# A change to a kernel

A Trainium2 kernel in raw Bass. Each change is traced through the code before it is run; then its result is given, and at the end why.

## The inputs

From the reference program:

~~~python
kernel_name = 'mk_adaln_d2_jaxref_r8_0a7223'
~~~

The reference program's inputs, by name, type and shape:

~~~text
L0_attn_x: float32 [4, 512, 256]
L0_attn_Wq: float32 [256, 256]
L0_attn_Wkv: float32 [32, 256]
L0_attn_Wo: float32 [256, 256]
L0_ffn_router_weight: float32 [64, 256]
L0_ffn_router_bias: float32 [64]
L0_ffn_expert_bias: float32 [64, 256]
L0_c: float32 [4, 256]
L0_wmod: float32 [256, 1536]
L1_attn_Wq: float32 [2048, 256]
L1_attn_Wk: float32 [2048, 256]
L1_attn_Wv: float32 [2048, 256]
L1_attn_Wo: float32 [256, 2048]
L1_attn_gq: float32 [128]
L1_attn_gk: float32 [128]
L1_ffn_lut: float32 [16]
L1_ffn_gate_idx: int32 [688, 256]
L1_ffn_up_idx: int32 [688, 256]
L1_ffn_down_idx: int32 [256, 688]
L1_c: float32 [4, 256]
L1_wmod: float32 [256, 1536]
~~~

## The kernel

This version passes the check below. Parts that the changes do not touch are left out, as marked.

~~~python
from contextlib import ExitStack
import concourse.bass as bass
from concourse import mybir
F32 = mybir.dt.float32
F32R = mybir.dt.float32r
BF16 = mybir.dt.bfloat16
I32 = mybir.dt.int32
ALU = mybir.AluOpType
ACT = mybir.ActivationFunctionType
AX = mybir.AxisListType
P = 128
NB = 4
SEQ = 512
QT = SEQ // P
D = 256
KT = D // P
NH = 16
HD0 = 16
HD1 = 128
HG = 4
NG = NH // HG
ITEMS = HG * QT
ITEMS0 = NH * QT
NE = 64
TOPK = 8
INTER = 688
MT = -(-INTER // P)
LAST = INTER - (MT - 1) * P
LUT = 16
NMOD = 6
SA, CA, GA, SB, CB, GB = range(NMOD)
LATER_MODS = ((0, 1), (0, 2), (1, 0), (1, 1), (1, 2))
NEWTON = 3
NORM_PARTS = 11 + NEWTON
EPS = 1e-5
NEG = -1e30
Q_SLOT = (0, 0, 0, 1, 1, 2)
K_SLOT = (0, 1, 2, 0, 1, 0)
SLOTS = len(Q_SLOT)
SHIFT = SLOTS * HD0
TURN = 29
VALUE = TURN + 2
AFTER = VALUE + 2
VW = 32
LAG1 = 3
SCORE_BANKS = (3, 4, 2)
class Chain:
    def __init__(self, eng, sem):
        self.eng, self.sem, self.base, self.n = eng, sem, 0, 0
    def begin(self, base):
        self.base, self.n = base, 0
    def mark(self, ins):
        self.n += 1
        ins.then_inc(self.sem, 1)
    def wait(self):
        self.eng.wait_ge(self.sem, self.base + self.n)
    def step(self, ins):
        self.mark(ins)
        self.wait()
def rsqrt_seed(dve, ch, y, t, v):
    ch.step(dve.tensor_scalar(t.bitcast(I32), v.bitcast(I32), 1, None, ALU.arith_shift_right))
    ch.mark(dve.tensor_scalar(y.bitcast(I32), t.bitcast(I32), -1.0, float(0x5F3759DF), ALU.mult, ALU.add))
def rsqrt_newton(dve, ch, y, t, v):
    ch.wait()
    ch.step(dve.tensor_tensor(t, y, y, ALU.mult))
    ch.step(dve.scalar_tensor_tensor(out=t, in0=t, scalar=-0.5, in1=v, op0=ALU.mult, op1=ALU.mult))
    ch.mark(dve.scalar_tensor_tensor(out=y, in0=t, scalar=1.5, in1=y, op0=ALU.add, op1=ALU.mult))
def at_step(n, lag, b, new, old):
    if n >= lag:
        return (n - lag, b) if new else (None, None)
    return (n - lag + ITEMS0, b - 1) if old else (None, None)
def f32(ap):
    return ap.bitcast(F32)
def build(nc, a, out):
    x_v = a["x"].rearrange("b (t p) d -> p (b t) d", p=P)
    out_v = out.rearrange("b (t p) d -> p (b t) d", p=P)
    q_parts = nc.dram_tensor("q_parts", (3, D, NB * SEQ), BF16).ap()
    h1_saved = nc.dram_tensor("h1_saved", (NB, P, 2 * KT * SEQ), F32).ap()
    wffn_saved = nc.dram_tensor("wffn_saved", (P, 2 * KT * INTER + MT * D), F32).ap()
    with ExitStack() as top:
        sems = {}
        def sem(name):
            if name not in sems:
                sems[name] = top.enter_context(nc.semaphore(name))
            return sems[name]
        def sb(stack, name, shape, dt=F32):
            return stack.enter_context(nc.sbuf_tensor(name, shape, dt))
        bank = [top.enter_context(nc.psum_tensor(f"bank{i}", [P, 512], F32)) for i in range(8)]
        x = sb(top, "x", [P, NB * QT, D])
        mod1 = sb(top, "mod1", [P, NB, NMOD, D])
        identf = sb(top, "identf", [P, P])
        identb = sb(top, "identb", [P, P], BF16)
        maskb = sb(top, "maskb", [P, P], BF16)
        maskT = sb(top, "maskT", [P, P], BF16)
        pad = sb(top, "pad", [P, 96])
        hN = sb(top, "hN", [P, QT, D])
        hH = sb(top, "hH", [P, KT, SEQ], F32R)
        hL = sb(top, "hL", [P, KT, SEQ], F32R)
        gqk = sb(top, "gqk", [P, 3])
        stats = sb(top, "stats", [P, QT, 6])
        mv = sb(top, "mv", [P, QT, 2])
        sm = sb(top, "sm", [P, 4, 2 * ITEMS])
        negmax = sb(top, "negmax", [P, ITEMS0])
        sums = sb(top, "sums", [P, ITEMS0])
        rsum = sb(top, "rsum", [P, ITEMS0])
        probs = sb(top, "probs", [P, 4, SEQ])
        ytmp = sb(top, "ytmp", [P, 2, D])
        s0 = ExitStack()
        wmod = sb(s0, "wmod", [P, 2, KT, NMOD * D])
        qhi = sb(s0, "qhi", [P, 2, SEQ], BF16)
        qmi = sb(s0, "qmi", [P, 2, SEQ], BF16)
        qlo = sb(s0, "qlo", [P, 2, SEQ], BF16)
        cB = sb(s0, "cB", [P, 2, KT, 1, P])
        qst = sb(s0, "qst", [P, NH * SEQ], BF16)
        mod = [sb(s0, "mod0", [P, NB, NMOD, D]), mod1]
        cT = sb(s0, "cT", [P, 2, KT, NB])
        sc = sb(s0, "sc", [P, 2, KT, NB])
        ones = sb(s0, "ones", [P, P])
        cB0 = sb(s0, "cB0", [P, KT, NB, P])
        W0N = D + P + HD0 + D + NE
        w0 = sb(s0, "w0", [P, KT, W0N])
        w0H = sb(s0, "w0H", [P, KT, W0N], F32R)
        w0L = sb(s0, "w0L", [P, KT, W0N], F32R)
        WQ, WK, WV, WO, WR = (slice(o, o + n) for o, n in
                              ((0, D), (D, P), (D + P, HD0), (D + P + HD0, D), (2 * D + P + HD0, NE)))
        ebias = sb(s0, "ebias", [NE, D])
        rbias = sb(s0, "rbias", [P, NE])
        kmask = sb(s0, "kmask", [P, 4 + QT])
        nmp = sb(s0, "nmp", [P, HG, P], BF16)
        nmr = sb(s0, "nmr", [P, HG, QT])
        q32 = probs[:, 0:KT, :]
        sgn = hN[:, 0:2, :]
        kst = sb(s0, "kst", [P, NB * SEQ], BF16)
        v0 = sb(s0, "v0", [P, NB * QT, HD0])
        vS = sb(s0, "vS", [P, QT, VW])
        rsum0_t = sb(s0, "rsum0_t", [P, QT, HG, 1])
        oRaw = sb(s0, "oRaw", [P, SEQ])
        oTok = sb(s0, "oTok", [P, QT, D])
        oH0 = sb(s0, "oH0", [P, KT, SEQ], F32R)
        oL0 = sb(s0, "oL0", [P, KT, SEQ], F32R)
        lg = sb(s0, "lg", [P, QT, NE])
        ex = sb(s0, "ex", [P, QT, NE])
        rest = sb(s0, "rest", [P, QT, NE])
        top8 = sb(s0, "top8", [P, QT, TOPK])
        rsm = sb(s0, "rsm", [P, 4, QT])
        wT = sb(s0, "wT", [NE, SEQ])
        lut = sb(s0, "lut", [P, LUT])
        idx = sb(s0, "idx", [P, MT * D], I32)
        wf = sb(s0, "wf", [P, MT * D])
        wft = sb(s0, "wft", [P, MT * D])
        hH2, hL2 = (w[:, 0:KT * SEQ].bitcast(F32R).rearrange("p (k t) -> p k t", k=KT) for w in (wf, wft))
        s0.close()
        s1 = ExitStack()
        wgH = sb(s1, "wgH", [P, 3 * KT, HG * HD1], F32R)
        wgL = sb(s1, "wgL", [P, 3 * KT, HG * HD1], F32R)
        woH = sb(s1, "woH", [P, HG, D], F32R)
        woL = sb(s1, "woL", [P, HG, D], F32R)
        wo = sb(s1, "wo", [P, HG, D])
        wg = sb(s1, "wg", [P, 3 * KT, HG * HD1])
        qk = sb(s1, "qk", [P, QT, 2, HG * HD1])
        qkst = sb(s1, "qkst", [P, QT * 2 * HG, 6])
        qT = sb(s1, "qT", [P, HG, SEQ])
        kT = sb(s1, "kT", [P, HG, SEQ])
        v1 = sb(s1, "v1", [P, QT, HG * HD1])
        pT1 = sb(s1, "pT1", [P, 2, QT * (QT + 1) // 2 * P])
        oH1 = sb(s1, "oH1", [P, HG, SEQ], F32R)
        oL1 = sb(s1, "oL1", [P, HG, SEQ], F32R)
        wguH = sb(s1, "wguH", [P, 2, KT, MT * P], F32R)
        wdH = sb(s1, "wdH", [P, MT, D], F32R)
        wdL = sb(s1, "wdL", [P, MT, D], F32R)
        wraw = sb(s1, "wraw", [P, max(INTER, MT * D // 2)])
        s1.close()
        s2 = ExitStack()
        sg = sb(s2, "sg", [P, 2, SEQ])
        hf = sb(s2, "hf", [P, 2, SEQ])
        hmH = sb(s2, "hmH", [P, MT, SEQ], F32R)
        hmL = sb(s2, "hmL", [P, MT, SEQ], F32R)
        sb(s2, "as_wo", [P, HG, D])
        wguL = sb(s2, "wguL", [P, 2, KT, MT * P], F32R)
        s2.close()
        def xb(b, t, n=1):
            return x[:, bass.ds(b * QT + t, n), :]
        def modb(l, b, c):
            return mod[l][:, bass.ds(b, 1), c, :]
        def mm3(pe, o, wH, wL, mH, mL, start, stop):
            pe.matmul(o, wL, mH, start=start, stop=False)
            pe.matmul(o, wH, mL, start=False, stop=False)
            return pe.matmul(o, wH, mH, start=False, stop=stop)
        class Norm:
            def __init__(self, name, layer, c, s):
                self.layer, self.c, self.s = layer, c, s
                self.h, self.tp, self.hi, self.lo = (sem(f"{name}_{w}") for w in ("h", "tp", "hi", "lo"))
            def dve(self, dve, ch, b, r):
                for part in range(NORM_PARTS):
                    self.dve_part(part, dve, ch, b, r)
            def dve_part(self, part, dve, ch, b, r, high=hH, low=hL):
                m, s = modb(self.layer, b, self.c), modb(self.layer, b, self.s)
                v, t, y = sm[:, 0, 0:QT], sm[:, 1, 0:QT], sm[:, 2, 0:QT]
                half = lambda i: slice(i * QT // 2, (i + 1) * QT // 2)
                if part < 2:
                    vector_carrier(dve)
                    for i in range(QT)[half(part)]:
                        last = dve.bn_stats(stats[:, i, :], xb(b, i))
                    ch.mark(last)
# ... lines 205 to 222 left out
                elif part < 8 + NEWTON:
                    ch.wait()
                    h = hN[:, half(part - 6 - NEWTON), :]
                    ch.mark(dve.tensor_tensor(h, h, m.to_broadcast([P, QT // 2, D]), ALU.mult))
                elif part < 10 + NEWTON:
                    ch.wait()
                    h = hN[:, half(part - 8 - NEWTON), :]
                    ins = dve.tensor_tensor(h, h, s.to_broadcast([P, QT // 2, D]), ALU.add)
                    ins.then_inc(self.h, 1)
                else:
                    for k in range(KT):
                        dve.wait_ge(self.hi, r * KT + k + 1)
                        dve.tensor_tensor(low[:, k, :], bank[6 + k][:, :], f32(high[:, k, :]),
                                          ALU.subtract).then_inc(self.lo, 1)
            def act(self, act, r, free, high=hH):
                free()
                for k in range(KT):
                    act.wait_ge(self.tp, r * KT + k + 1)
                    act.activation(high[:, k, :], bank[6 + k][:, :], ACT.Copy).then_inc(self.hi, 1)
            def pe(self, pe, r):
                pe.wait_ge(self.h, (r + 1) * 2)
                for k in range(KT):
                    for t in range(QT):
                        last = pe.transpose(bank[6 + k][:, t * P:(t + 1) * P], hN[:, t, k * P:(k + 1) * P],
                                            identf[:, :])
                    last.then_inc(self.tp, 1)
            def wait_ready(self, pe, r):
                pe.wait_ge(self.lo, (r + 1) * KT)
        norm_a0 = Norm("norm_a0", 0, CA, SA)
        norm_f0 = Norm("norm_f0", 0, CB, SB)
        norm_a1 = Norm("norm_a1", 1, CA, SA)
        norm_f1 = Norm("norm_f1", 1, CB, SB)
        loaded_c, loaded_w0, loaded_x, loaded_idx, loaded_misc = map(
            sem, ("loaded_c", "loaded_w0", "loaded_x", "loaded_idx", "loaded_misc"))
        loaded_m0, loaded_m, loaded_x0, consts, q_hi, k_hi = map(
            sem, ("loaded_m0", "loaded_m", "loaded_x0", "consts", "q_hi", "k_hi"))
# ... lines 259 to 264 left out
        q_loaded = [sem(f"q_loaded{g}") for g in range(NG)]
        s0_pe, max0, nm_split, nm_pe, nm_ready, st_pe, exp0, pv0, v_moved, o_copied, o_turned, oev0 = map(
            sem, ("scores0", "max0", "negmax_split", "negmax_turned", "negmax_ready", "scoresT0", "exp0", "pv0",
                  "v_moved", "o_copied", "o_turned", "o0_ready"))
        ot_pe, ot_hi, ot_lo, y0_pe = map(sem, ("oT_pe", "oT_hi", "oT_lo", "y0_pe"))
        r_pe, r_nmax, r_exp, r_w, r_tp, r_wT, r_y = map(
            sem, ("route_pe", "route_max", "route_exp", "route_w", "route_tp", "route_wT", "route_y"))
        h1_stored = sem("h1_stored")
        gat, gat_dma = sem("gathered"), sem("gathered_dma")
        w1_loaded, w1_hi, w1_lo, h1_loaded, gqk_ready = map(
            sem, ("w1_loaded", "w1_hi", "w1_lo", "h1_loaded", "gqk_ready"))
# ... lines 276 to 287 left out
        def vector_carrier(dve):
            dve.memset(pad[:, carriers[0]:carriers[0] + 1], 0.0)
            carriers[0] += 1
        def tensor_carrier(pe, o):
            pe.matmul(o, identb[:, :], identb[:, :], start=True, stop=True)
        block = top.enter_context(nc.Block())
        @block.sync
        def _(sp):
# ... lines 296 to 298 left out
            sp.dma_start(x[:, 0:QT, :], x_v[:, 0:QT, :]).then_inc(loaded_x0, 16)
            for name, cols in (("wq0", WQ), ("wk0", WK), ("wv0", WV), ("wo0", WO), ("wr", WR)):
                sp.dma_start(w0[:, :, cols], a[name].rearrange("(k p) n -> p k n", p=P)).then_inc(loaded_w0, 16)
            sp.dma_start(x[:, QT:, :], x_v[:, QT:, :]).then_inc(loaded_x, 16)
            sp.dma_start(wmod[:, 0, :, 2 * D:], wm[0][:, :, 2 * D:]).then_inc(loaded_m, 16)
# ... lines 304 to 306 left out
            sp.dma_start(ebias[:, :], a["ebias"]).then_inc(loaded_misc, 16)
            sp.dma_start(rbias[:, :], a["rbias"].to_broadcast([P, NE])).then_inc(loaded_misc, 16)
            with sp.Fori(0, NB) as b:
                for m in range(KT):
                    sp.wait_ge(q_split, (b * KT + m + 1) * 2)
                    for i, part in enumerate((qhi, qmi, qlo)):
                        sp.dma_start(q_parts[i, m * P:(m + 1) * P, bass.ds(b * SEQ, SEQ)],
                                     part[:, m, :]).then_inc(q_stored, 16)
            sp.wait_ge(k_read, NB)
            sp.wait_ge(q_stored, NB * KT * 3 * 16)
            def load_q(b, g):
                for s, part in enumerate(Q_SLOT):
                    sp.dma_start(qst[s * HD0:(s + 1) * HD0, g * HG * SEQ:(g + 1) * HG * SEQ].rearrange("d (h t) -> d h t", h=HG),
                                 q_parts[part].rearrange("(h d) t -> d h t", d=HD0)[:, g * HG:(g + 1) * HG, bass.ds(b * SEQ, SEQ)]
                                 ).then_inc(q_loaded[g], 16)
            for g in range(NG):
                load_q(0, g)
            with sp.Fori(1, NB) as b:
                for g in range(NG):
                    sp.wait_ge(st_pe, (b - 1) * ITEMS0 + (g + 1) * ITEMS)
                    load_q(b, g)
            def load_w1(g):
                sp.dma_start(wg[:, :, :], a["wqkv"][g].rearrange("p (k n) -> p k n", k=3 * KT)).then_inc(w1_loaded, 16)
                sp.dma_start(wo[:, :, :], a["wo1"][g].rearrange("(h p) n -> p h n", p=P)).then_inc(w1_loaded, 16)
            def load_h1(b):
                sp.dma_start(f32(hH[:, :, :]).rearrange("p k t -> p (k t)"), h1_saved[b, :, 0:KT * SEQ]).then_inc(h1_loaded, 16)
                sp.dma_start(f32(hL[:, :, :]).rearrange("p k t -> p (k t)"), h1_saved[b, :, KT * SEQ:]).then_inc(h1_loaded, 16)
            sp.wait_ge(st_pe, NB * ITEMS0)
            load_w1(0)
            sp.wait_ge(r_pe, NB)
            sp.wait_ge(h1_stored, (NB - 1) * 32)
            load_h1(0)
            sp.wait_ge(h1_stored, NB * 32)
            def load_later_h1(g):
                with sp.Fori(1, NB) as b:
                    sp.wait_ge(p1_pe, (g * NB + b) * 3 * QT)
                    load_h1(b)
            with sp.Fori(0, NG - 1) as g:
                load_later_h1(g)
                sp.wait_ge(w1_lo, (g + 1) * (3 * KT + HG))
                load_w1(g + 1)
                sp.wait_ge(p1_pe, (g + 1) * NB * 3 * QT)
                load_h1(0)
            load_later_h1(NG - 1)
            with sp.Fori(0, NB) as b:
                for t2 in range(2):
                    sp.wait_ge(x2_add, b * 2 + t2 + 1)
                    sp.dma_start(out_v[:, bass.ds(b * QT + 2 * t2, 2), :], xb(b, 2 * t2, 2)).then_inc(stored, 16)
            sp.wait_ge(stored, NB * 2 * 16)
        @block.gpsimd
        def _(pool):
            pool.memset(identf[:, :], 0.0).then_inc(consts, 1)
            pool.memset(ones[:, :], 0.0).then_inc(consts, 1)
            pool.wait_ge(consts, 2)
            pool.affine_select(out=identf[:, :], in_=identf[:, :], compare_op=ALU.not_equal, fill=1.0, base=0,
                               pattern=[[-1, P]], channel_multiplier=1).then_inc(consts, 1)
            pool.affine_select(out=maskb[:, :], in_=ones[:, :], compare_op=ALU.is_ge, fill=NEG, base=0,
                               pattern=[[-1, P]], channel_multiplier=1).then_inc(consts, 1)
            pool.affine_select(out=maskT[:, :], in_=ones[:, :], compare_op=ALU.is_ge, fill=NEG, base=0,
                               pattern=[[1, P]], channel_multiplier=-1).then_inc(consts, 1)
            pool.memset(nmp[:, :, :], 0.0).then_inc(consts, 1)
            pool.wait_ge(consts, 6)
            pool.tensor_copy(identb[:, :], identf[:, :]).then_inc(consts, 1)
            pool.memset(vS[:, :, :], 1.0).then_inc(consts, 1)
            pool.memset(ones[:, :], 1.0).then_inc(consts, 1)
            n = [0]
            def link(ins):
                n[0] += 1
                ins.then_inc(gat, 1)
                pool.wait_ge(gat, n[0])
            pool.dma_start(lut[:, :], a["lut"].to_broadcast([P, LUT])).then_inc(loaded_idx, 16)
            jobs = [(a[f"idx_{w}"].rearrange("(k p) n -> p k n", p=P), P, 0, KT * INTER, n * KT * INTER)
                    for n, w in enumerate(("gate", "up"))]
            jobs += [(a["idx_down"][0:(MT - 1) * P, :].rearrange("(m p) n -> p m n", p=P), P, 0, (MT - 1) * D,
                      2 * KT * INTER),
                     (a["idx_down"][(MT - 1) * P:, :], LAST, (MT - 1) * D, D, 2 * KT * INTER + (MT - 1) * D)]
            link(pool.memset(wf[:, :], 0.0))
            for i, (src, rows, o, cols, at) in enumerate(jobs):
                part = idx[0:rows, o:o + cols]
                if len(src.shape) == 3:
                    part = part.rearrange("p (k n) -> p k n", k=src.shape[1])
                pool.dma_start(part, src).then_inc(loaded_idx, 16)
                pool.wait_ge(loaded_idx, (i + 2) * 16)
                if i:
                    pool.wait_ge(gat_dma, i * 16)
                if i == 3:
                    link(pool.memset(wf[:, o:o + cols], 0.0))
                part, acc, tmp = idx[0:rows, o:o + cols], wf[0:rows, o:o + cols], wft[0:rows, o:o + cols]
                for j in range(LUT):
                    link(pool.tensor_scalar(tmp if j else acc, part, float(j), lut[0:rows, j:j + 1],
                                            ALU.is_equal, ALU.mult))
                    if j:
                        link(pool.tensor_tensor(acc, acc, tmp, ALU.add))
                pool.dma_start(wffn_saved[:, at:at + cols], wf[:, o:o + cols]).then_inc(gat_dma, 16)
            pool.wait_ge(h1_stored, NB * 32)
            pool.wait_ge(gat_dma, 4 * 16)
            pool.memset(f32(wguH[:, :, :, INTER:]), 0.0).then_inc(f_zero, 1)
            pool.wait_ge(w1_lo, NG * (3 * KT + HG))
            pool.memset(f32(wguL[:, :, :, INTER:]), 0.0).then_inc(f_zero, 1)
            strips = [((w * KT + k) * INTER, wguH[:, w, k, 0:INTER], wguL[:, w, k, 0:INTER])
                      for w in range(2) for k in range(KT)]
            strips += [(2 * KT * INTER + j * (MT * D // 2), wdH[:, j * MT // 2:(j + 1) * MT // 2, :],
                        wdL[:, j * MT // 2:(j + 1) * MT // 2, :]) for j in range(2)]
            for i, (at, hi, lo) in enumerate(strips):
                cols = INTER if i < 2 * KT else MT * D // 2
                raw = wraw[:, 0:cols]
                if i >= 2 * KT:
                    raw = raw.rearrange("p (m n) -> p m n", n=D)
                if i:
                    pool.wait_ge(f_lo, i)
                pool.dma_start(wraw[:, 0:cols], wffn_saved[:, at:at + cols]).then_inc(f_loaded, 16)
                pool.wait_ge(f_loaded, (i + 1) * 16)
                pool.tensor_copy(hi, raw).then_inc(f_hi, 1)
                pool.wait_ge(f_hi, i + 1)
                pool.tensor_tensor(lo, raw, f32(hi), ALU.subtract).then_inc(f_lo, 1)
        @block.scalar
        def _(act):
            act.wait_ge(loaded_c, 16)
            act.activation(sc[:, :, :, :], cT[:, :, :, :], ACT.Silu).then_inc(silu_c, 1)
            def copy_mod(u, o, l, b, c):
                act.wait_ge(mod_pe, u + 1)
                for j in range(2):
                    last = act.activation(mod[l][:, b, 2 * c + j, :], o[:, j * D:(j + 1) * D], ACT.Copy,
                                          bias=1.0 if 2 * c + j in (CA, CB) else 0.0)
                last.then_inc(mod_done, 1)
            for b in range(NB):
                copy_mod(b, bank[4 + b % 2], 0, b, 0)
            act.wait_ge(loaded_w0, 5 * 16)
            act.activation(w0H[:, :, :], w0[:, :, :], ACT.Copy).then_inc(w0_hi, 1)
            def qkv0(b, following):
                for m in range(KT):
                    act.wait_ge(qkv_pe, b * (KT + 2) + m + 1)
# ... lines 439 to 442 left out
                    act.activation(qhi[:, m, :], q32[:, m, :], ACT.Copy).then_inc(q_hi, 1)
                act.wait_ge(qkv_pe, b * (KT + 2) + KT + 1)
                act.wait_ge(k_read, b)
                act.activation(qst[:, 0:SEQ], bank[2][:, :], ACT.Copy).then_inc(k_hi, 1)
                act.wait_ge(qkv_pe, (b + 1) * (KT + 2))
                act.activation(v0[:, bass.ds(b * QT, QT), :], bank[3][:, 0:QT * HD0].rearrange("p (t d) -> p t d", d=HD0),
                               ACT.Copy).then_inc(v_read, 1)
                if following is not None:
                    norm_a0.act(act, following, lambda: act.wait_ge(qkv_pe, following * (KT + 2)))
                for j, (l, c) in enumerate(LATER_MODS):
                    copy_mod(NB + b * len(LATER_MODS) + j, bank[4 + j % 2], l, b, c)
            norm_a0.act(act, 0, lambda: None)
            with act.Fori(0, NB - 1) as b:
                qkv0(b, b + 1)
            qkv0(NB - 1, None)
            def after0(n, b, last):
                if n == 31 and last:
                    act.wait_ge(q_stored, NB * KT * 3 * 16)
                    split_w1(0)
                if n in (3, 4):
                    k = n - 3
                    act.wait_ge(ot_pe, b * KT + k + 1)
                    act.wait_ge(y0_pe, b * 2)
                    act.activation(oH0[:, k, :], bank[6 + k][:, :], ACT.Copy).then_inc(ot_hi, 1)
                elif n == 25:
                    norm_f0.act(act, b, lambda: act.wait_ge(h1_stored, b * 32))
                elif n == 30:
                    act.wait_ge(r_nmax, b + 1)
                    for t in range(QT):
                        act.activation(ex[:, t, :], lg[:, t, :], ACT.Exp, bias=rsm[:, 0, t:t + 1],
                                       accum_out=rsm[:, 1, t:t + 1]).then_inc(r_exp, 1)
                elif n == 38:
                    act.wait_ge(r_tp, b + 1)
                    act.activation(wT[:, :], bank[7][0:NE, :], ACT.Copy).then_inc(r_wT, 1)
                elif n == 60:
                    if last:
                        norm_a1.act(act, b, lambda: act.wait_ge(gat_dma, 4 * 16), hH2)
                    else:
                        norm_a1.act(act, b, lambda: act.wait_ge(r_pe, b + 1))
                elif n == 62:
                    act.wait_ge(norm_a1.lo, (b + 1) * KT)
                    high, low = (hH2, hL2) if last else (hH, hL)
                    act.dma_start(h1_saved[b, :, 0:KT * SEQ], f32(high[:, :, :]).rearrange("p k t -> p (k t)")).then_inc(h1_stored, 16)
                    act.dma_start(h1_saved[b, :, KT * SEQ:], f32(low[:, :, :]).rearrange("p k t -> p (k t)")).then_inc(h1_stored, 16)
            def split_w1(g):
                act.wait_ge(w1_loaded, (g + 1) * 32)
                act.wait_ge(p1_pe, g * NB * 3 * QT)
                for c in range(3 * KT):
                    act.activation(wgH[:, c, :], wg[:, c, :], ACT.Copy).then_inc(w1_hi, 1)
                act.wait_ge(y1_pe, g * NB * 2)
                for c in range(HG):
                    act.activation(woH[:, c, :], wo[:, c, :], ACT.Copy).then_inc(w1_hi, 1)
            def steps0(b, scores=False, values=False, after=False, end=False):
                for n in range(ITEMS0):
                    i, batch = at_step(n, TURN, b, scores, values)
                    if i is not None:
                        w = SEQ - i % QT * P
                        act.wait_ge(st_pe, batch * ITEMS0 + i + 1)
                        act.wait_ge(pv0, batch * ITEMS0 + max(i - 3, 0))
                        act.activation(probs[:, i % 4, 0:w], bank[2 + i % 2][:, 0:w], ACT.Exp).then_inc(exp0, 1)
                    for t in range(QT):
                        i, batch = at_step(n, 4 + t, b, scores, values)
                        if i is not None and i % ITEMS == ITEMS - 1:
                            g = i // ITEMS
                            act.wait_ge(nm_pe, batch * NG + g + 1)
                            to = qst[SHIFT:P, g * HG * SEQ:(g + 1) * HG * SEQ].rearrange("p (h t q) -> p h t q", h=HG, t=QT)
                            act.activation(to[:, :, t, :], bank[4][SHIFT:P, :].rearrange("p (h q) -> p h q", h=HG),
                                           ACT.Copy, scale=kmask[SHIFT:P, 4 + t:5 + t]).then_inc(nm_ready, 1)
                    i, batch = at_step(n, VALUE, b, scores, values)
                    if i == 0:
                        act.wait_ge(pv0, batch * ITEMS0)
                        act.activation(vS[:, :, 0:HD0], v0[:, bass.ds(batch * QT, QT), :], ACT.Copy).then_inc(v_moved, 1)
                    i, batch = at_step(n, VALUE + 1, b, scores, values)
                    if i is not None and i % ITEMS == ITEMS - 1:
                        act.wait_ge(pv0, batch * ITEMS0 + i + 1)
                        act.wait_ge(o_turned, batch * NG + i // ITEMS)
                        act.activation(oRaw[:, :], bank[5][:, :], ACT.Copy).then_inc(o_copied, 1)
# ... lines 520 to 533 left out
            def rounds1(g):
                with act.Fori(0, NB) as b:
# ... lines 536 to 538 left out
                    for u in range(3 * QT):
                        act.wait_ge(p1_pe, it * 3 * QT + u + 1)
                        dst = qk[:, u // 2, u % 2, :] if u < 2 * QT else v1[:, u - 2 * QT, :]
                        act.activation(dst, bank[u % 3][:, :], ACT.Copy).then_inc(p1_act, 1)
                    for u in range(2 * QT):
# ... lines 544 to 546 left out
                        act.activation(dst, bank[u % 3][:, :].rearrange("p (h t) -> p h t", h=HG), ACT.Copy,
                                       scale=1.0 if u % 2 else gqk[:, 2:3]).then_inc(tr_act, 1)
                    for s in range(ITEMS + LAG1 + 2):
                        i = s - LAG1
                        if 0 <= i < ITEMS:
                            h, t = i // QT, i % QT
                            act.wait_ge(t1_pe, it * ITEMS + i + 1)
                            act.wait_ge(pv1, it * HG + max(h - 1, 0))
                            at = t * (t + 1) // 2 * P
                            act.activation(pT1[:, h % 2, at:at + (t + 1) * P], bank[5 + i % 2][:, 0:(t + 1) * P],
                                           ACT.Copy).then_inc(ev1, 1)
                        if s < ITEMS:
# ... lines 559 to 574 left out
            def swiglu(b, following):
                for m in range(MT):
                    act.wait_ge(gu_pe, b * MT + m + 1)
                    act.wait_ge(f_h, b * MT + max(m - 1, 0))
                    act.activation(sg[:, m % 2, :], bank[2 * (m % 2)][:, :], ACT.Silu).then_inc(f_silu, 1)
                    act.wait_ge(f_h, b * MT + m + 1)
                    act.wait_ge(y2_pe, b * 2)
                    act.activation(hmH[:, m, :], hf[:, m % 2, :], ACT.Copy).then_inc(f_hhi, 1)
                if following is not None:
                    norm_f1.act(act, following, lambda: act.wait_ge(gu_pe, following * MT))
            norm_f1.act(act, 0, lambda: act.wait_ge(p1_pe, NG * NB * 3 * QT))
            act.wait_ge(y1_pe, NG * NB * 2)
            with act.Fori(0, NB - 1) as b:
# ... lines 588 to 590 left out
        def _(dve):
# ... lines 592 to 599 left out
            def norm_parts(b):
                norm_ch.begin(b * NORM_STEPS)
                for part in range(NORM_PARTS - 1):
                    norm_a0.dve_part(part, dve, norm_ch, b, b)
                assert norm_ch.n == NORM_STEPS, norm_ch.n
            def qkv0(b, following):
                dve.wait_ge(mod_pe, NB + b * len(LATER_MODS))
                dve.tensor_copy(cB[:, :, :, :, :], sc[:, :, :, bass.ds(b, 1)].rearrange(
                    "p l k (b one) -> p l k b one", one=1).to_broadcast([P, 2, KT, 1, P])).then_inc(cb_ready, 1)
                norm_a0.dve_part(NORM_PARTS - 1, dve, norm_ch, b, b)
                if following is not None:
# ... lines 611 to 619 left out
                dve.wait_ge(k_hi, b + 1)
                kb, lo = bank[2][:, :], probs[:, 2, :]
                hb, mb = qst[:, 0:SEQ], qst[:, SEQ:2 * SEQ]
                ch.step(dve.tensor_tensor(lo, kb, hb, ALU.subtract))
                ch.step(dve.tensor_copy(mb, lo))
                ch.step(dve.tensor_tensor(lo, lo, mb, ALU.subtract))
                ch.step(dve.tensor_scalar(lo, lo, kmask[:, 2:3], kmask[:, 3:4], ALU.mult, ALU.add))
                ch.step(dve.scalar_tensor_tensor(out=lo, in0=mb, scalar=kmask[:, 1:2], in1=lo, op0=ALU.mult, op1=ALU.add))
                dve.scalar_tensor_tensor(out=kst[:, bass.ds(b * SEQ, SEQ)], in0=hb, scalar=kmask[:, 0:1], in1=lo,
                                         op0=ALU.mult, op1=ALU.add).then_inc(k_read, 1)
                assert ch.n == QK0_STEPS, ch.n
# ... lines 631 to 639 left out
            qkv0(NB - 1, None)
            dve.wait_ge(mod_done, NB + NB * len(LATER_MODS))
            ch = chains[2]
            def after0(n, b, last):
# ... lines 644 to 660 left out
                elif n in (9, 10):
                    t2 = n - 9
                    dve.wait_ge(y0_pe, b * 2 + t2 + 1)
                    ch.step(dve.tensor_tensor(ytmp[:, :, :], bank[6 + t2][:, :].rearrange("p (t d) -> p t d", d=D),
                                              modb(0, b, GA).to_broadcast([P, 2, D]), ALU.mult))
                    ch.step(dve.tensor_tensor(xb(b, 2 * t2, 2), xb(b, 2 * t2, 2), ytmp[:, :, :], ALU.add))
                elif 11 <= n < 10 + NORM_PARTS:
# ... lines 668 to 670 left out
                elif n == 29:
                    dve.wait_ge(r_pe, b + 1)
                    ch.step(dve.tensor_tensor(lg[:, :, :], bank[6][:, 0:QT * NE].rearrange("p (t e) -> p t e", e=NE),
                                              rbias[:, :].rearrange("p (one e) -> p one e", one=1).to_broadcast([P, QT, NE]), ALU.add))
                    dve.tensor_reduce(rsm[:, 0, :], lg[:, :, :], AX.X, ALU.max, negate=True).then_inc(r_nmax, 1)
                elif n == 32:
# ... lines 677 to 689 left out
                elif n == 35:
                    ch.step(dve.tensor_reduce(rsm[:, 3, :], ex[:, :, :], AX.X, ALU.add))
                    ch.step(dve.tensor_tensor(rsm[:, 3, :], rsm[:, 3, :], rsm[:, 2, :], ALU.mult))
                    dve.tensor_tensor(ex[:, :, :], ex[:, :, :], rsm[:, 2, :].rearrange("p (t one) -> p t one", one=1).to_broadcast([P, QT, NE]),
                                      ALU.mult).then_inc(r_w, 1)
                elif n == 41:
# ... lines 696 to 701 left out
                elif n in (42, 43):
                    h = hN[:, 2 * (n - 42):2 * (n - 42) + 2, :]
                    ch.mark(dve.tensor_tensor(h, h, modb(0, b, GB).to_broadcast([P, 2, D]), ALU.mult))
                elif n in (44, 45):
                    ch.wait()
# ... lines 707 to 710 left out
                elif 46 <= n < 45 + NORM_PARTS:
                    norm_a1.dve_part(n - 46, dve, ch, b, b)
                elif n == 61:
                    norm_a1.dve_part(NORM_PARTS - 1, dve, ch, b, b, *((hH2, hL2) if last else ()))
                    assert ch.n == NB0_STEPS, ch.n
            def split_w1(g, which):
                for c in range(3 * KT + HG)[which]:
                    dve.wait_ge(w1_hi, g * (3 * KT + HG) + c + 1)
                    whole, hi, lo = (w[:, c, :] for w in (wg, wgH, wgL)) if c < 3 * KT else (
                        w[:, c - 3 * KT, :] for w in (wo, woH, woL))
                    dve.tensor_tensor(lo, whole, f32(hi), ALU.subtract).then_inc(w1_lo, 1)
            def steps0(b, scores=False, values=False, after=False, end=False):
                for n in range(ITEMS0):
                    if scores:
                        w = (n % QT + 1) * P
                        dve.wait_ge(s0_pe, b * ITEMS0 + n + 1)
                        dve.tensor_reduce(negmax[:, n:n + 1], bank[n % 2][:, 0:w], AX.X, ALU.max,
                                          negate=True).then_inc(max0, 1)
                    i, batch = at_step(n, 1, b, scores, values)
                    if i is not None and i % ITEMS == ITEMS - 1:
                        g = i // ITEMS
                        nm = negmax[:, g * ITEMS:(g + 1) * ITEMS].rearrange("p (h t) -> p h t", t=QT)
                        hi, mi, lo = (nmp[:, :, SHIFT + j * QT:SHIFT + (j + 1) * QT] for j in range(3))
                        nm_ch.begin((batch * NG + g) * 3)
                        dve.wait_ge(max0, batch * ITEMS0 + i + 1)
                        dve.wait_ge(nm_pe, batch * NG + g)
                        nm_ch.step(dve.tensor_copy(hi, nm))
                        nm_ch.mark(dve.tensor_tensor(nmr[:, :, :], nm, hi, ALU.subtract))
                    i, batch = at_step(n, 2, b, scores, values)
                    if i is not None and i % ITEMS == ITEMS - 1:
                        nm_ch.wait()
                        nm_ch.step(dve.tensor_copy(mi, nmr[:, :, :]))
                        dve.tensor_tensor(lo, nmr[:, :, :], mi, ALU.subtract).then_inc(nm_split, 1)
                    i, batch = at_step(n, VALUE + 2, b, scores, values)
                    if i is not None and i % ITEMS == ITEMS - 1:
# ... lines 746 to 752 left out
                        dve.tensor_tensor(
                            oTok[:, :, g * HG * HD0:(g + 1) * HG * HD0].rearrange("p t (h d) -> p t h d", d=HD0),
                            pv[:, :, :, 0:HD0], rsum0_t[:, :, :, :].to_broadcast([P, QT, HG, HD0]),
                            ALU.mult).then_inc(oev0, 1)
                    i, batch = at_step(n, AFTER, b - 1, after, end)
# ... lines 758 to 771 left out
            def add_y1(it, b):
                for t2 in range(2):
                    dve.wait_ge(y1_pe, it * 2 + t2 + 1)
                    dve.tensor_tensor(ytmp[:, :, :], bank[5 + t2][:, :].rearrange("p (t d) -> p t d", d=D),
                                      modb(1, b, GA).to_broadcast([P, 2, D]), ALU.mult).then_inc(y1_gated, 1)
                    dve.wait_ge(y1_gated, it * 2 + t2 + 1)
                    dve.tensor_tensor(xb(b, 2 * t2, 2), xb(b, 2 * t2, 2), ytmp[:, :, :], ALU.add).then_inc(x1_add, 1)
                    dve.wait_ge(x1_add, it * 2 + t2 + 1)
            def round1(it, before):
# ... lines 781 to 800 left out
                for u in range(2 * QT):
                    rows = qk[:, u // 2, u % 2, :].rearrange("p (h d) -> p h d", d=HD1)
                    r = sm[:, 2, u * HG:(u + 1) * HG].rearrange("p (h one) -> p h one", one=1)
                    dve.tensor_tensor(rows, rows, r.to_broadcast([P, HG, HD1]), ALU.mult).then_inc(qk_norm, 1)
                if before is not None:
                    add_y1(it - 1, before)
# ... lines 807 to 829 left out
            def rounds1(g):
                round1(g * NB, None)
                with dve.Fori(1, NB) as b:
                    round1(g * NB + b, b - 1)
# ... lines 834 to 841 left out
            def swiglu(b, following):
# ... lines 843 to 855 left out
                for t2 in range(2):
                    dve.wait_ge(y2_pe, b * 2 + t2 + 1)
                    dve.tensor_tensor(ytmp[:, :, :], bank[4 + t2][:, :].rearrange("p (t d) -> p t d", d=D),
                                      modb(1, b, GB).to_broadcast([P, 2, D]), ALU.mult).then_inc(y2_gated, 1)
                    dve.wait_ge(y2_gated, b * 2 + t2 + 1)
                    dve.tensor_tensor(xb(b, 2 * t2, 2), xb(b, 2 * t2, 2), ytmp[:, :, :], ALU.add).then_inc(x2_add, 1)
# ... lines 862 to 869 left out
        def _(pe):
            def modulation(o, c_rows, l, c):
                for k in range(KT):
                    last = pe.matmul(o, c_rows[k], wmod[:, l, k, c * 2 * D:(c + 1) * 2 * D],
                                     start=(k == 0), stop=(k == KT - 1))
                last.then_inc(mod_pe, 1)
# ... lines 876 to 884 left out
            def qkv0(b, following):
# ... lines 886 to 906 left out
                for j, (l, c) in enumerate(LATER_MODS):
                    pe.wait_ge(mod_done, NB + b * len(LATER_MODS) + max(j - 1, 0))
                    modulation(bank[4 + j % 2][:, :], [cB[:, l, k, 0, :] for k in range(KT)], l, c)
            with pe.Fori(0, NB - 1) as b:
                qkv0(b, b + 1)
            qkv0(NB - 1, None)
            pe.wait_ge(mod_done, NB + NB * len(LATER_MODS))
            pe.wait_ge(k_read, NB)
            pe.wait_ge(v_read, NB)
# ... lines 916 to 955 left out
            def steps0(b, scores=False, values=False, after=False, end=False):
                for n in range(ITEMS0):
# ... lines 958 to 967 left out
                    if i is not None:
                        h, k = i // QT, i % QT
                        w = SEQ - k * P
                        if i % ITEMS == 0:
                            pe.wait_ge(nm_ready, (batch * NG + i // ITEMS + 1) * QT)
                        pe.wait_ge(exp0, batch * ITEMS0 + max(i - 1, 0))
                        pe.matmul(bank[2 + i % 2][:, 0:w], kst[:, bass.ds(batch * SEQ + k * P, P)],
                                  qst[:, h * SEQ + k * P:(h + 1) * SEQ], start=True, stop=False)
                        pe.matmul(bank[2 + i % 2][:, 0:P], identb[:, :], maskT[:, :], start=False,
                                  stop=True).then_inc(st_pe, 1)
                    if scores:
                        h, t = n // QT, n % QT
                        w = (t + 1) * P
                        if n % ITEMS == 0:
                            pe.wait_ge(q_loaded[n // ITEMS], (b + 1) * SLOTS * 16)
                        pe.wait_ge(max0, b * ITEMS0 + max(n - 1, 0))
                        pe.matmul(bank[n % 2][:, 0:w], qst[0:SHIFT, h * SEQ + t * P:h * SEQ + w],
                                  kst[0:SHIFT, bass.ds(b * SEQ, w)], start=True, stop=False)
# ... lines 986 to 988 left out
                    if i is not None:
# ... lines 990 to 993 left out
                        if i % ITEMS == 0:
                            pe.wait_ge(o_copied, batch * NG + i // ITEMS)
                        pe.wait_ge(exp0, batch * ITEMS0 + i + 1)
                        pe.matmul(bank[5][rows, k * P:], vS[:, k, :], probs[:, i % 4, 0:SEQ - k * P],
                                  start=(k == 0), stop=(k == QT - 1)).then_inc(pv0, 1)
# ... lines 999 to 1013 left out
            def out_proj1(it):
                for t in range(QT):
                    rows = slice(t * P, (t + 1) * P)
                    for h in range(HG):
                        if t == 0:
                            pe.wait_ge(o1_lo, it * HG + h + 1)
                        last = mm3(pe, bank[5 + t // 2][:, (t % 2) * D:(t % 2 + 1) * D], oH1[:, h, rows], oL1[:, h, rows],
                                   woH[:, h, :], woL[:, h, :], h == 0, h == HG - 1)
                    if t % 2:
                        last.then_inc(y1_pe, 1)
            def round1(g, it, first):
                pe.wait_ge(w1_lo, g * (3 * KT + HG) + (3 * KT if first else 3 * KT + HG))
                pe.wait_ge(h1_loaded, (it + 1) * 32)
                pe.wait_ge(exp1, it * ITEMS)
# ... lines 1028 to 1114 left out
RSQRT_STEPS = 2 + 3 * NEWTON
NORM_STEPS = 2 + 2 + RSQRT_STEPS + 2 + 2
# ... lines 1117 to 1119 left out
def kernel(**inputs):
# ... lines 1121 to 1126 left out
    for part in range(3):
        for t in range(QT):
            kmask[SHIFT + part * QT + t, 4 + t] = 1
    for s, part in enumerate(K_SLOT):
# ... lines 1131 to 1133 left out
    arrays = {
# ... lines 1135 to 1139 left out
        "wk0": np.tile(wk.T, (1, P // HD0)),
# ... lines 1141 to 1156 left out
    aps = {k: nc.dram_tensor(f"in_{k}", v.shape, mybir.dt.from_np(v.dtype), kind="ExternalInput").ap()
           for k, v in arrays.items()}
    out = nc.dram_tensor("out", (NB, SEQ, D), F32, kind="ExternalOutput").ap()
# ... lines 1160 to 1163 left out
~~~

## The check

Each version is built for the chip and then run in the instruction-level simulator with its race detector on. The run must end, and the outputs must be finite and agree with the reference within bounds. A version can fail by a data race, a semaphore race, a deadlock, NaN or inf, wrong values, a read of memory that it has not written, or a refusal by the build. The simulator fills memory that was never written with NaN and refuses most reads of bytes that still belong to an earlier tile.

## Change 1, to the kernel above

~~~diff
--- before.py
+++ after.py
@@ -27,6 +27,7 @@
 MT = -(-INTER // P)
 LAST = INTER - (MT - 1) * P
 LUT = 16
+PIECE = INTER // 2
 NMOD = 6
 SA, CA, GA, SB, CB, GB = range(NMOD)
 LATER_MODS = ((0, 1), (0, 2), (1, 0), (1, 1), (1, 2))
@@ -105,6 +106,7 @@
         rsum = sb(top, "rsum", [P, ITEMS0])
         probs = sb(top, "probs", [P, 4, SEQ])
         ytmp = sb(top, "ytmp", [P, 2, D])
+        lut1 = sb(top, "lut1", [P, LUT])
         s0 = ExitStack()
         wmod = sb(s0, "wmod", [P, 2, KT, NMOD * D])
         qhi = sb(s0, "qhi", [P, 2, SEQ], BF16)
@@ -144,8 +146,6 @@
         top8 = sb(s0, "top8", [P, QT, TOPK])
         rsm = sb(s0, "rsm", [P, 4, QT])
         wT = sb(s0, "wT", [NE, SEQ])
-        lut = sb(s0, "lut", [P, LUT])
-        idx = sb(s0, "idx", [P, MT * D], I32)
         wf = sb(s0, "wf", [P, MT * D])
         wft = sb(s0, "wft", [P, MT * D])
         hH2, hL2 = (w[:, 0:KT * SEQ].bitcast(F32R).rearrange("p (k t) -> p k t", k=KT) for w in (wf, wft))
@@ -165,6 +165,11 @@
         pT1 = sb(s1, "pT1", [P, 2, QT * (QT + 1) // 2 * P])
         oH1 = sb(s1, "oH1", [P, HG, SEQ], F32R)
         oL1 = sb(s1, "oL1", [P, HG, SEQ], F32R)
+        sg1 = ExitStack()
+        gidx = sb(sg1, "gidx", [P, PIECE], I32)
+        gacc = sb(sg1, "gacc", [P, PIECE])
+        gtmp = sb(sg1, "gtmp", [P, PIECE])
+        sg1.close()
         wguH = sb(s1, "wguH", [P, 2, KT, MT * P], F32R)
         wdH = sb(s1, "wdH", [P, MT, D], F32R)
         wdL = sb(s1, "wdL", [P, MT, D], F32R)
@@ -374,32 +379,28 @@
                 n[0] += 1
                 ins.then_inc(gat, 1)
                 pool.wait_ge(gat, n[0])
-            pool.dma_start(lut[:, :], a["lut"].to_broadcast([P, LUT])).then_inc(loaded_idx, 16)
-            jobs = [(a[f"idx_{w}"].rearrange("(k p) n -> p k n", p=P), P, 0, KT * INTER, n * KT * INTER)
-                    for n, w in enumerate(("gate", "up"))]
-            jobs += [(a["idx_down"][0:(MT - 1) * P, :].rearrange("(m p) n -> p m n", p=P), P, 0, (MT - 1) * D,
-                      2 * KT * INTER),
-                     (a["idx_down"][(MT - 1) * P:, :], LAST, (MT - 1) * D, D, 2 * KT * INTER + (MT - 1) * D)]
-            link(pool.memset(wf[:, :], 0.0))
-            for i, (src, rows, o, cols, at) in enumerate(jobs):
-                part = idx[0:rows, o:o + cols]
-                if len(src.shape) == 3:
-                    part = part.rearrange("p (k n) -> p k n", k=src.shape[1])
+            pool.dma_start(lut1[:, :], a["lut"].to_broadcast([P, LUT])).then_inc(loaded_idx, 16)
+            jobs = [(a[f"idx_{w}"][k * P:(k + 1) * P, o:o + PIECE], P, PIECE, n * KT * INTER + k * INTER + o)
+                    for n, w in enumerate(("gate", "up")) for k in range(KT) for o in range(0, INTER, PIECE)]
+            jobs += [(a["idx_down"][m * P:min((m + 1) * P, INTER), :], min(P, INTER - m * P), D, 2 * KT * INTER + m * D)
+                     for m in range(MT)]
+            pool.wait_ge(st_pe, NB * ITEMS0)
+            for i, (src, rows, cols, at) in enumerate(jobs):
+                part, acc, tmp = gidx[0:rows, 0:cols], gacc[0:rows, 0:cols], gtmp[0:rows, 0:cols]
                 pool.dma_start(part, src).then_inc(loaded_idx, 16)
                 pool.wait_ge(loaded_idx, (i + 2) * 16)
                 if i:
                     pool.wait_ge(gat_dma, i * 16)
-                if i == 3:
-                    link(pool.memset(wf[:, o:o + cols], 0.0))
-                part, acc, tmp = idx[0:rows, o:o + cols], wf[0:rows, o:o + cols], wft[0:rows, o:o + cols]
+                if rows < P:
+                    link(pool.memset(gacc[:, 0:cols], 0.0))
                 for j in range(LUT):
-                    link(pool.tensor_scalar(tmp if j else acc, part, float(j), lut[0:rows, j:j + 1],
+                    link(pool.tensor_scalar(tmp if j else acc, part, float(j), lut1[0:rows, j:j + 1],
                                             ALU.is_equal, ALU.mult))
                     if j:
                         link(pool.tensor_tensor(acc, acc, tmp, ALU.add))
-                pool.dma_start(wffn_saved[:, at:at + cols], wf[:, o:o + cols]).then_inc(gat_dma, 16)
+                pool.dma_start(wffn_saved[:, at:at + cols], gacc[:, 0:cols]).then_inc(gat_dma, 16)
             pool.wait_ge(h1_stored, NB * 32)
-            pool.wait_ge(gat_dma, 4 * 16)
+            pool.wait_ge(gat_dma, len(jobs) * 16)
             pool.memset(f32(wguH[:, :, :, INTER:]), 0.0).then_inc(f_zero, 1)
             pool.wait_ge(w1_lo, NG * (3 * KT + HG))
             pool.memset(f32(wguL[:, :, :, INTER:]), 0.0).then_inc(f_zero, 1)
@@ -476,7 +477,7 @@
                     act.activation(wT[:, :], bank[7][0:NE, :], ACT.Copy).then_inc(r_wT, 1)
                 elif n == 60:
                     if last:
-                        norm_a1.act(act, b, lambda: act.wait_ge(gat_dma, 4 * 16), hH2)
+                        norm_a1.act(act, b, lambda: None, hH2)
                     else:
                         norm_a1.act(act, b, lambda: act.wait_ge(r_pe, b + 1))
                 elif n == 62:
~~~

### Trace

1. The hunks, in order.
 - Hunk 1 adds `PIECE = INTER // 2` = 344.
 - Hunk 2 adds `lut1` [128, 16] F32, 64 bytes per partition, to the `top` stack.
 - Hunk 3 drops `lut` (64 bytes) and `idx` (6144 bytes) from `s0`, so `wf` and `wft` move down 6208 bytes, and `hH2` and `hL2` move with them.
 - Hunk 4 adds `gidx`, `gacc`, `gtmp` (1376 bytes each) in `sg1`, placed after `oL1` and closed before `wguH`.
 - Hunk 5 makes the gather 14 small jobs over `gidx`/`gacc`/`gtmp`, starting after `pool.wait_ge(st_pe, NB * ITEMS0)`. Its final wait becomes `len(jobs) * 16`.
 - Hunk 6 removes the `gat_dma` wait in front of the last `norm_a1.act` into `hH2`.

2. Hunk 1 and the job shapes. The gate and up jobs are 2 weights x 2 values of k x 2 offsets (0, 344) = 8, each [128, 344]. The down jobs are m = 0..5, each 256 columns, with 128 rows for five and 688 - 640 = 48 for the last. The total is 14. Target columns for gate are 0, 344, 688, 1032; for up, 1376, 1720, 2064, 2408; for down, 2752 + 256m, ending at 4288. `wffn_saved` has 2752 + 1536 = 4288 columns, so every column is written once and none lies outside. The comprehension's `n` does not touch the list `n` used by `link`.

3. Semaphores within the gather. `lut1` and job 0 give `loaded_idx` = 32, and job 0 waits for 32. A middle job, i = 7, waits for 144 = 9 x 16; the last, i = 13, waits for 240. Only `lut1` and job 0 share the semaphore in flight, and the wait needs both in full, which meets the rule in the Trainium skill's page "DMA: Bandwidth & Descriptors" on shared DMA semaphores. Before `gacc` is overwritten, job i waits for `gat_dma` at 16i, so the previous store has landed. `gidx` is reloaded only after the previous job's last `link` wait. The counts are sound.

4. Could an unwritten byte be stored? For full rows, j = 0 writes `acc` over all 128 rows. For the last job, `rows < P` gives a memset of `gacc[:, 0:256]` first, linked before the arithmetic on rows 0:48. `lut1` is written by DMA before its first read. Nothing unwritten reaches the store. The operands are all SBUF, which the Pool engine may access.

5. Could the new wait deadlock? Pool waits for `st_pe` = 4 x 64 = 256, which PE raises from its own stream. The printed Pool work that others need early, the constants, precedes it. Removing `gat_dma` from ACT also removes a dependency. No cycle shows.

6. Where do the new buffers lie? `s0` and `s1` start at the same address, called 0 here. Running ends in `s0`, in bytes per partition: `wmod` 24576, `qhi`/`qmi`/`qlo` 30720, `cB` 32768, `qst` 49152, `mod0` 73728, `cT` and `sc` 73856, `ones` 74368, `cB0` 78464. The three `w0` arrays, at 2 x 720 x 4 = 5760 each, end at 95744. Then `ebias` 96768, `rbias` 97024, `kmask` 97056, `nmp` 98080, `nmr` 98144, `kst` 102240, `v0` 103264, `vS` 103776, `rsum0_t` 103840, `oRaw` 105888, `oTok` 109984, `oH0` 114080, `oL0` 118176, `lg` 119200, `ex` 120224, `rest` 121248, `top8` 121376, `rsm` 121440, `wT` 123488, `wf` 129632, `wft` 135776.

7. Running ends in `s1`: `wgH` 12288, `wgL` 24576, `woH` 28672, `woL` 32768, `wo` 36864, `wg` 49152, `qk` 65536, `qkst` 66304, `qT` 74496, `kT` 82688, `v1` 90880, `pT1` 101120, `oH1` 109312, `oL1` 117504. The new ones follow: `gidx` 117504–118880, `gacc` 118880–120256, `gtmp` 120256–121632. As a check on the layout, `wo` and `wg` cover 32768–49152, exactly `qst`, and `load_w1(0)` is guarded by the last `st_pe`, the last read of `qst`. Every size is a multiple of 32 bytes, so small alignment padding would not move these figures.

8. What is underneath? `gidx` covers the end of `oL0` and 704 bytes of `lg`. `gacc` covers the rest of `lg`, all of `ex` and 32 bytes of `rest`. `gtmp` covers the remainder of `rest`, `top8`, `rsm` and the start of `wT`. Is all of that dead when `st_pe` reaches 256?

9. The schedule of the last batch, b = 3. Transposed score item i is issued TURN = 29 steps after its score step. Item 63 therefore falls at 63 + 29 = 92, which is n = 28 of the tail pass. `after0` uses `at_step(n, AFTER, b - 1, after, end)` with AFTER = 33, so `after0(0, 3)` comes at step 33 of that pass, past the last `st_pe`. ACT writes `ex` at `after0` step 30: `act.activation(ex[:, t, :], lg[:, t, :], ACT.Exp, bias=rsm[:, 0, t:t + 1], ...)`. DVE writes `lg` and `rsm` at step 29, multiplies `ex` at step 35, and ACT fills `wT` at step 38. All of the last batch's routing comes after the event that releases Pool.

10. Does another wait order Pool against this? After `st_pe` the only Pool waits before the first job's writes are `loaded_idx` and its own `gat`; `gat_dma` is also Pool's own store. `h1_stored`, which would cover the routing, is waited on only after the job loop. In the other direction, the printed DVE line at step 29 waits for `r_pe` and ACT at step 30 for `r_nmax`; those come from the routing chain, not from the gather. Some `after0` lines are left out, yet Pool's stream is printed whole here, so nothing delays it until routing ends. The DMA into `gidx` and DVE's write of `lg` have no order, nor have Pool's `gacc` writes and ACT's `ex` writes. This is the finding.

11. Could the gather finish first on its own speed? Each job is 31 linked Pool operations, 14 jobs in all, and timing supplies no ordering anyway. An actual overlap could also corrupt router logits or the saved weights.

12. Remaining places. `hH2` (123488–127584) and `hL2` (129632–133728) no longer have a gather writer, so hunk 6's removed wait closes. Later, `wguH` at 117504–129792 covers both `hH2` and the gather buffers; its first writes wait for `h1_stored` = 128 and `gat_dma` = 224, which orders both. `wraw` is loaded from `wffn_saved` after the same `gat_dma` wait. `wf` and `wft` end lower than before.

13. Weighing. The gather's counts, coverage and liveness hold. The fault is placement: the `st_pe` wait frees `qst`, but not `oL0`, `lg`, `ex`, `rest`, `top8`, `rsm` and `wT`, which the last batch still uses. The missing order exists on every schedule, while wrong numbers would only follow from a particular overlap. The forecast is a data race in SBUF, between the Pool gather and the last batch's routing.

Verdict before the run: it fails with a data race (chance of passing: 4 in 100).

### Result

The version failed with a data race.

~~~text
RaceCondition: Single-core race (core 0)
WRITE(oL0) without proper synchronization with prior op READ(gidx) which is Pool instruction #17, but this WRITE is only synchronized with Pool instructions through #14.
Prior Instruction I-391 :  PL TensorScalarPtr wait:S[loaded_idx]>=32 out=[dt.float32@gacc_set:[[344, 128], [1, 344]]] in=[dt.int32@gidx_set:[[344, 128], [1, 344]], 0, dt.float32@lut1_set:[[16, 128], [1, 1]]] op0=AluOpType.is_equal reverse0=False op1=AluOpType.mult reverse1=False apply_transpose=False is_tensor_scalar_addr=False is_scalar_tensor_tensor=False is_tensor_tensor_scan=False negate_second_output=False  update:S[gathered]++1
Current Instruction I-4866 : DVE TensorTensor wait:S[oT_hi]>=8 out=[dt.float32r@oL0_set+512:[[1024, 128], [1, 512]]] in=[dt.float32@bank7_set:[[512, 128], [1, 512]], dt.float32@oH0_set+512:[[1024, 128], [1, 512]]] op=AluOpType.subtract  update:S[oT_lo]++1
~~~

## Trying a fix

Steps 8, 10 and 13 found this: Pool's #17 reads `gidx`, while DVE's I-4866, at `oT_hi` 8, writes the `oL0` tail beneath. `st_pe` comes too early. Pool must await the last batch's end; `h1_stored` at `NB * 32` orders all three buffers and keeps their placement.

~~~diff
--- before.py
+++ after.py
@@ -385,5 +385,5 @@
             jobs += [(a["idx_down"][m * P:min((m + 1) * P, INTER), :], min(P, INTER - m * P), D, 2 * KT * INTER + m * D)
                      for m in range(MT)]
-            pool.wait_ge(st_pe, NB * ITEMS0)
+            pool.wait_ge(h1_stored, NB * 32)
             for i, (src, rows, cols, at) in enumerate(jobs):
                 part, acc, tmp = gidx[0:rows, 0:cols], gacc[0:rows, 0:cols], gtmp[0:rows, 0:cols]
~~~

The last `h1_stored` DMAs follow `norm_a1.lo`, hence the output projection and, likely through the left-out DVE waits, every routing read. ACT no longer awaits `gat_dma`, so no cycle forms. In `s1` the three buffers start after `oL1`, so layer 1's rounds miss them, and `wguH` still awaits 224. The remaining risk is a reader of `wT` or a second fault in left-out lines; it is small against the ordering gained. Chance of passing: 90 in 100.

The patched version passed the check.

The run confirms that waiting for `h1_stored` removes the reported race and exposes no other; it was not run on a chip. The patch cures the fault by ordering and gives up overlap of the gather with the last batch's tail. It relies on hunk 6: with that `gat_dma` wait kept, the two would wait on each other. The try's "must await the last batch's end" is too strong: the order has to reach only the last use of what lies beneath the three buffers, and the last `h1_stored` DMAs read `hH2` and `hL2`, which lie clear of them. An earlier release, at `norm_a1.lo`, is untested; its cover of the routing rests on left-out lines.

## Why change 1 failed

Overlapping accesses by two engines need an order where at least one of them writes: the Trainium skill's page "Trainium Architecture — The Big Picture" calls unsynchronised access to the same memory a hazard. Before the change, `idx`, `wf` and `wft` shared bytes with no other buffer of `s0` except `hH2` and `hL2`, which reused `wf` and `wft` after the `gat_dma` wait, and `wguH` was touched only after `h1_stored`. A chip would be exposed too: engines run independently, and floats landing in `gidx` mid-job would spoil the selected weights, if timing brings the overlap.

The trace in hindsight. The forecast was right. Steps 6 to 8 decided it by laying `s1` over `s0`, with step 10 showing that no Pool wait covers the gap. Step 8 found the reported overlap, but steps 9 and 10 followed `lg` and `ex` instead. Those pairs belong to the same fault, and the patched version's wait covers them.

One count is false: step 11 says "Each job is 31 linked Pool operations", but the 48-row job adds a memset, making 32.

Step 9 assumes the tail call of `steps0`, which is left out, and step 5's "No cycle shows" leans on left-out PE lines. The pass of the patched version agrees with the trace on the gather's coverage and counts, and on the `gat_dma` wait removed before `hH2`, though no hunk was tested alone.

To carry over. When scratch buffers move into a region that shares addresses with an earlier phase, compute their byte ranges, list every old buffer beneath them, and check that the releasing wait follows the last use of each, not just of the buffer it was written for.
